# A change to a kernel

A Trainium2 kernel in raw Bass. Each change is traced through the code before it is run; then its result is given, and at the end why.

## The inputs

From the reference program:

~~~python
kernel_name = 'mk_macaron_d1_jaxref_r8_41ccc1'
~~~

The reference program's inputs, by name, type and shape:

~~~text
L0_attn_x: float32 [1, 2048, 128]
L0_attn_W_kv: float32 [128, 32]
L0_attn_g_kv: float32 [32]
L0_attn_W_kdec: float32 [32, 128]
L0_attn_W_vdec: float32 [32, 128]
L0_attn_W_q: float32 [128, 64]
L0_attn_W_qdec: float32 [64, 128]
L0_attn_W_krope: float32 [128, 512]
L0_attn_W_qrope: float32 [64, 512]
L0_attn_W_o: float32 [128, 128]
L0_ffn_Wqkv: float32 [6, 128, 3072]
L0_ffn_q_scale: float32 [6, 64]
L0_ffn_k_scale: float32 [6, 64]
L0_ffn_Wo: float32 [6, 1024, 128]
L0_ffn_ln_g: float32 [6, 128]
L0_ffn_ln_b: float32 [6, 128]
L0_ffn_W1: float32 [6, 128, 682]
L0_ffn_b1: float32 [6, 682]
L0_ffn_W2: float32 [6, 341, 128]
L0_ffn_b2: float32 [6, 128]
~~~

## The kernel

This version passes the check below. Parts that the changes do not touch are left out, as marked.

~~~python
from contextlib import ExitStack
import numpy as np
import concourse.bass as bass
from concourse import mybir
class NormBuffers:
    def __init__(self, M, V, src, xc, sq, ve, rs, dg):
        self.M, self.V, self.src, self.xc, self.sq, self.ve, self.rs, self.dg = M, V, src, xc, sq, ve, rs, dg
ALU = mybir.AluOpType
ACT = mybir.ActivationFunctionType
F32 = mybir.dt.float32
BF16 = mybir.dt.bfloat16
X = mybir.AxisListType.X
P = 128
T = 2048
TILES = T // P
DEPTH = 6
HEADS = 16
DH = 64
WIN = 32
HU = 4
UT = HEADS // HU
UNITS = TILES * UT
KEYS = P + WIN
INNER = 341
CH = [(0, 128), (128, 128), (256, 85)]
G = 4
GT = T // G
NEG = -1.0e30
LN_EPS = 1e-5
QR, KR, CD, RD = 64, 32, 8, 32
# ... lines 31 to 43 stand in the diff
    " wl_in wl_zero wl_slots lat_ready lat_sq lat_q lat_ms lat_mse lat_pow lat_diag lat_rs lat_spread lat_kv v_mm v_copied"
    " a_ready b_ready ra_ready rb_ready rope_ready"
    " q_roped sel_ready sc_ready row_max row_top row_neg row_exp ptl_ready ptl_even ptl_odd pv_part ol_copied ol_summed"
    " ol_rec ol_normed"
    " lo_tr lo_copied lo_mm lo_added"
)
def tables():
    f = np.float32
    half = np.arange(0, DH, 2, dtype=f)
    inv = (f(1.0) / (f(10000.0) ** (half / f(DH)))).astype(f)
# ... lines 54 to 56 left out
    base = ((half + f(0.4 * DH)) / f(1.4 * DH)).astype(f)
    base = np.concatenate([base, base])
    local = (np.arange(T) % P - P // 2) / (WIN // 2)
    grow = base[None, :].astype(np.float64) ** local[:, None]
    cos, sin = np.cos(fr), np.sin(fr)
    sgn = np.concatenate([-np.ones(DH // 2), np.ones(DH // 2)])
    wc = np.stack([cos * grow, cos / grow], 1)
    ws = np.stack([sin * sgn * grow, sin * sgn / grow], 1)
    wc = wc.reshape(TILES, P, 2, DH).transpose(1, 0, 2, 3)
    ws = ws.reshape(TILES, P, 2, DH).transpose(1, 0, 2, 3)
    carry = (base.astype(np.float64) ** (P / (WIN // 2)))
    carry = np.concatenate([carry, carry])[:, None]
    i, j = np.arange(P)[:, None], np.arange(P)[None, :]
    main = np.where((j <= i) & (j >= i - WIN), 0.0, NEG)
    js = np.arange(WIN)[None, :]
    side = np.where((i < WIN) & (js >= i), 0.0, NEG)
    wmask = np.stack([np.concatenate([main, np.full((P, WIN), NEG)], 1),
# ... lines 74 to 84 left out
    out = dict(ident=np.eye(P), wc=wc, ws=ws, carry=carry, wmask=wmask, causal=causal, ac=ac, as_=as_)
    return {k: np.ascontiguousarray(v, dtype=f) for k, v in out.items()}
def macaron_kernel(nc, i, c, out):
    with ExitStack() as ctx:
        def sb(name, shape, dt=F32):
            return ctx.enter_context(nc.sbuf_tensor(name, shape, dt))
        z = {n: ctx.enter_context(nc.semaphore(n)) for n in SEMAPHORES.split()}
        x_res = sb("x_res", [P, T])
        x_a = sb("x_a", [P, 1 + T + P])
        x_b = sb("x_b", [P, 1 + T])
        ident = sb("ident", [P, P])
        ident_h = sb("ident_h", [P, P], BF16)
        wmask = sb("wmask", [P, 2, KEYS], BF16)
# ... lines 98 to 101 left out
        neg_half = sb("neg_half", [P, 2 * HU])
# ... lines 103 to 105 left out
        load_input(nc, z, c, x_dram, x_res, x_a, x_b, ident, ident_h, wmask, causal, carry_f, mean_w, ones_w, neg_half, zeros)
        outer_norm(nc, z, "na", 0, x_res, x_a, ident, mean_w, ones_w, neg_half)
        window_stack(nc, z, i, c, 0, G, x_a, x_b, ident, ident_h, wmask, carry_f, mean_w, ones_w, neg_half, zeros)
        mix(nc, z, 0, x_res, x_a)
        n1 = G + DEPTH * G
        outer_norm(nc, z, "nb", n1, x_res, x_a, ident, mean_w, ones_w, neg_half)
        latent_attention(nc, z, i, c, x_res, x_a, x_b, ident, ident_h, causal, ones_w, neg_half, zeros)
        outer_norm(nc, z, "nc", n1 + G, x_res, x_a, ident, mean_w, ones_w, neg_half)
        window_stack(nc, z, i, c, 1, n1 + 2 * G, x_a, x_b, ident, ident_h, wmask, carry_f, mean_w, ones_w, neg_half, zeros)
        mix(nc, z, 1, x_res, x_a)
        store_output(nc, z, out_dram, x_res, ident)
def load_input(nc, z, c, x_dram, x_res, x_a, x_b, ident, ident_h, wmask, causal, carry_f, mean_w, ones_w, neg_half, zeros):
    with ExitStack() as st:
        x_tok = st.enter_context(nc.sbuf_tensor("x_tok", [P, TILES, P], F32))
        wmask_f = st.enter_context(nc.sbuf_tensor("wmask_f", [P, 2, KEYS], F32))
# ... lines 121 to 124 left out
        def _(sp):
            sp.dma_start(ident[:, :], c["ident"]).then_inc(z["const_in"], 16)
# ... lines 127 to 132 left out
        def _(pool):
            nc.gpsimd.memset(mean_w[:, :], 1.0 / P).then_inc(z["consts_ready"], 1)
            nc.gpsimd.memset(neg_half[:, :], -0.5).then_inc(z["x_a_ready"], 1)
            nc.gpsimd.memset(ones_w[:, :], 1.0).then_inc(z["consts_ready"], 1)
            nc.gpsimd.memset(zeros[:, :], 0.0).then_inc(z["consts_ready"], 1)
            nc.gpsimd.memset(x_a[:, :], 0.0).then_inc(z["consts_ready"], 1)
            nc.gpsimd.memset(x_b[:, 0:1], 0.0).then_inc(z["consts_ready"], 1)
# ... lines 140 to 150 left out
        def _(dve):
            dve.wait_ge(z["const_in"], 64)
            nc.vector.tensor_copy(ident_h[:, :], ident[:, :]).then_inc(z["consts_ready"], 1)
            nc.vector.tensor_copy(wmask[:, :, :], wmask_f[:, :, :]).then_inc(z["consts_ready"], 1)
            nc.vector.tensor_copy(causal[:, :], causal_f[:, :]).then_inc(z["consts_ready"], 1)
# ... lines 156 to 167 left out
        mm = pe.matmul(b.V[:, m:m + 1], b.sq(n)[:, m * P:(m + 1) * P], mean_w[:, 0:1], start=True, stop=True)
# ... lines 169 to 172 left out
def norm_centre(nc, z, dve, b, q, n):
# ... lines 174 to 177 left out
    nc.vector.tensor_tensor(b.xc(n), b.src(n), b.M, ALU.subtract).then_inc(z["ln_centred"], 1)
# ... lines 179 to 183 left out
def norm_eps(nc, z, dve, b, q, n):
# ... lines 185 to 187 left out
    nc.vector.tensor_scalar(b.ve, b.V[:, 0:GT // P], LN_EPS, None, ALU.add).then_inc(z["vare_ready"], 1)
# ... lines 189 to 193 left out
def norm_diagonal(nc, z, dve, b, ident, q, n):
# ... lines 195 to 197 left out
    nc.vector.tensor_tensor(b.dg[:, :, :], ident[:, :].unsqueeze(1).to_broadcast([P, GT // P, P]),
                            b.rs.unsqueeze(2).to_broadcast([P, GT // P, P]), ALU.mult).then_inc(z["ln_diag"], 1)
def outer_norm(nc, z, tag, q0, x_res, x_a, ident, mean_w, ones_w, neg_half):
    with ExitStack() as st:
# ... lines 202 to 204 left out
        ps = st.enter_context(nc.psum_tensor(f"{tag}_ps", [P, 2, GT], F32))
# ... lines 206 to 211 left out
        def _(pe):
            pe.wait_ge(z["consts_ready"], 8)
# ... lines 214 to 228 left out
        def _(dve):
            for n in range(G + 1):
                if n < G:
                    norm_centre(nc, z, dve, b, q0 + n, n)
                if n >= 1:
                    m = n - 1
                    norm_eps(nc, z, dve, b, q0 + m, m)
                    norm_diagonal(nc, z, dve, b, ident, q0 + m, m)
                    dve.wait_ge(z["rstd_ready"], q0 + m + 1)
                    nc.vector.tensor_tensor(x_a[:, 1 + m * GT:1 + (m + 1) * GT], b.xc(m), b.V, ALU.mult).then_inc(z["ln_scaled"], 1)
def window_stack(nc, z, i, c, k, q0, x_a, x_b, ident, ident_h, wmask, carry_f, mean_w, ones_w, neg_half, zeros):
    with ExitStack() as st:
        def sb(name, shape, dt=F32):
            return st.enter_context(nc.sbuf_tensor(f"{name}_{k}", shape, dt))
        w_qkv = sb("w_qkv", [P, 3, HEADS * DH])
        w_o = sb("w_o", [P, HEADS * DH // P, P])
# ... lines 245 to 247 left out
        qk_sc = sb("qk_sc", [P, 2, DH])
        qk_sw = sb("qk_sw", [P, 2, DH])
        wcos = sb("wcos", [P, TILES + 1, 2, DH])
        wsin = sb("wsin", [P, TILES + 1, 2, DH])
        tab_c = sb("tab_c", [P, 2, 2, DH])
        tab_s = sb("tab_s", [P, 2, 2, DH])
        xs = sb("xs", [P, 2, P])
        QK = 2 * HU * DH
        sq = sb("sq", [P, 2, QK])
        ss = sb("ss", [P, 2, 2 * HU])
        ssm = sb("ssm", [P, 2, 2 * HU])
        inv = sb("inv", [P, 2, 2 * HU])
        qn = sb("qn", [P, 2, QK])
        t1 = sb("t1", [P, 2, QK])
        t2 = sb("t2", [P, 2, QK])
        rot = sb("rot", [P, 4, QK])
# ... lines 264 to 278 stand in the diff
        fdg = sb("fdg", [P, GT // P, P])
        fsc = sb("fsc", [P, GT])
        hm = sb("hm", [P, 4, GT])
        ps = st.enter_context(nc.psum_tensor(f"ps_{k}", [P, 8, 512], F32))
        fb = NormBuffers(
            M=ps[:, 0, :], V=ps[:, 1, :], src=lambda n: f2["src"][:, n % 2, :],
            xc=lambda n: f2["xc"][:, n % 2, :], sq=lambda n: f2["sq"][:, n % 2, :],
            ve=fsmall[:, 0, :], rs=fsmall[:, 1, :], dg=fdg)
        L0 = k * DEPTH
# ... lines 288 to 294 stand in the diff
            with eng.Fori(1, TILES // 2) as pair:
                for s in range(8):
                    slot(s, pair, "steady")
            for s in range(8):
                slot(s, TILES // 2, "last")
        def clock(L, s, pair, part):
            def live(lag):
                return {"first": s >= lag, "steady": True, "last": s < lag}[part]
            def had(lag, back):
                return part != "first" or s - lag - back >= 0
            def done(lag, back=0):
                return (L + L0) * UNITS + pair * 8 + (s - lag - back + 1)
            return live, had, done
        def tile_no(L, s, pair):
            return (L + L0) * (TILES + 1) + pair * 2 + (s // UT + 1)
        def tiles_out(L, s, pair):
            return (L + L0) * TILES + pair * 2 + (s - LAG_Y - (UT - 1)) // UT + 1
        block = st.enter_context(nc.Block())
        @block.sync
        def _(sp):
            sp.dma_start(wcos[:, 0:TILES], c["wc"]).then_inc(z["const_in"], 16)
            sp.dma_start(wsin[:, 0:TILES], c["ws"]).then_inc(z["const_in"], 16)
            hf = DH // 2
            def attention_weights(L):
                sp.dma_start(w_qkv[:, :, :], i["L0_ffn_Wqkv"][bass.ds(L, 1)].rearrange("a p (t n) -> p (a t) n", t=3)).then_inc(z["wa_in"], 16)
                sp.dma_start(w_o[:, :, :], i["L0_ffn_Wo"][bass.ds(L, 1)].rearrange("a (c p) n -> p (a c) n", p=P)).then_inc(z["wa_in"], 16)
            def attention_scales(L):
                for q, name in enumerate(("L0_ffn_q_scale", "L0_ffn_k_scale")):
                    row = i[name][bass.ds(L, 1)]
                    sp.dma_start(qk_sc[:, q, :], row.to_broadcast([P, DH])).then_inc(z["wa_in"], 16)
                    sp.dma_start(qk_sw[:, q, 0:hf], row[:, hf:DH].to_broadcast([P, hf])).then_inc(z["wa_in"], 16)
                    sp.dma_start(qk_sw[:, q, hf:DH], row[:, 0:hf].to_broadcast([P, hf])).then_inc(z["wa_in"], 16)
            def feed_forward_weights(L):
                sp.dma_start(w_1[:, :], i["L0_ffn_W1"][bass.ds(L, 1)].rearrange("a p n -> p (a n)")).then_inc(z["wf_in"], 16)
                whole = 2 * P
                sp.dma_start(w_2[:, 0:2, :], i["L0_ffn_W2"][bass.ds(L, 1), 0:whole].rearrange("a (c p) n -> p (a c) n", p=P)).then_inc(z["wf_in"], 16)
                sp.dma_start(w_2[0:INNER - whole, 2, :], i["L0_ffn_W2"][bass.ds(L, 1), whole:INNER].rearrange("a p n -> p (a n)")).then_inc(z["wf_in"], 16)
                with nc.allow_non_contiguous_dma(reason="vectors onto partitions"):
                    for q, name in enumerate(("L0_ffn_ln_g", "L0_ffn_ln_b", "L0_ffn_b2")):
                        sp.dma_start(vec[:, q:q + 1], i[name][bass.ds(L, 1)].rearrange("a p -> p a")).then_inc(z["wf_in"], 16)
                    for q in range(2):
                        for m, (lo, w) in enumerate(CH):
                            b1 = i["L0_ffn_b1"][bass.ds(L, 1), q * INNER + lo:q * INNER + lo + w]
# ... lines 338 to 340 left out
            feed_forward_weights(0)
            with sp.Fori(1, DEPTH) as L:
                sp.wait_ge(z["y_ready"], (L + L0) * TILES)
                attention_weights(L)
                sp.wait_ge(z["tab_ready"], (L + L0) * (2 * TILES + 2))
                attention_scales(L)
                sp.wait_ge(z["x_a_ready"], (L + L0) * G + 1)
# ... lines 348 to 359 stand in the diff
                    flat = lambda t: t[:, bass.ds(tile, 1)].rearrange("p a q d -> p (a q) d")
                    nc.gpsimd.tensor_tensor(tab_c[:, par], flat(wcos), qk_sc[:, :, :], ALU.mult).then_inc(z["tab_ready"], 1)
                    nc.gpsimd.tensor_tensor(tab_s[:, par], flat(wsin), qk_sw[:, :, :], ALU.mult).then_inc(z["tab_ready"], 1)
                pool.wait_ge(z["wa_in"], (L + L0 + 1) * WA)
# ... lines 364 to 370 stand in the diff
                                pool.wait_ge(z["t2_ready"], 2 * done(0, 2))
                            scaled_tables(pair * 2 + (par + 1), (par + 1) % 2)
                        pool.wait_ge(z["clamped"], done(0))
# ... lines 374 to 390 stand in the diff
                        nc.gpsimd.tensor_tensor(k_car[:, m % UT], qkt[:, m % 2, 2:4, P - WIN:P], carry_f[:, 0:1].unsqueeze(2).to_broadcast([P, 2, WIN]), ALU.mult).then_inc(z["k_carried"], 1)
                slots(pool, slot)
                for n in range(G):
# ... lines 394 to 400 stand in the diff
                def slot(s, pair, part):
                    live, had, done = clock(L, s, pair, part)
                    if live(0):
                        u = s % UT
                        pe.wait_ge(z["xs_ready"], 2 * tile_no(L, s, pair))
                        if had(0, 2):
                            pe.wait_ge(z["squared"], done(0, 2))
                            pe.wait_ge(z["normed"], done(0, 2))
# ... lines 409 to 429 stand in the diff
                        for b in range(2):
                            m = wmask[:, 0 if first else 1].unsqueeze(1).to_broadcast([P, 2, KEYS])
                            pe.matmul(scores[:, b], ident_h[:, :], m, start=True, stop=False, skip_group_check=True)
                            h0 = 64 * b
                            for r in range(2):
                                q = qkt[h0:h0 + 64, n % 2, r, :]
                                pe.matmul(scores[:, b, r, 0:P], q, qkt[h0:h0 + 64, n % 2, 2 + r, :],
                                          start=False, stop=False, skip_group_check=True)
                                mm = pe.matmul(scores[0:WIN, b, r, P:KEYS], q[:, 0:WIN], k_car[h0:h0 + 64, n % UT, r, :],
                                               start=False, stop=True, skip_group_check=True)
# ... lines 440 to 457 stand in the diff
                        if not live(LAG_V):
                            mm.then_inc(z["vs_ready"], 1)
                    if live(LAG_V):
                        n = (s - LAG_V) % 8
                        if had(LAG_V, 1) and not live(LAG_P):
                            pe.wait_ge(z["v_read"], done(LAG_V, 1))
# ... lines 464 to 481 stand in the diff
                        pe.wait_ge(z["v_read"], done(LAG_O))
# ... lines 483 to 510 stand in the diff
                pe.wait_ge(z["x_b_ready"], (g + 1) * TILES)
                q1 = q0 + L * G
                def mean(n):
                    pe.wait_ge(z["sh_lo"], g * G + (n + 1))
                    pe.wait_ge(z["sh_hi"], g * G + (n + 1))
                    norm_mean(nc, z, pe, fb, mean_w, q1 + n, n)
                def up(n, m):
# ... lines 518 to 550 left out
        def _(act):
            with act.Fori(0, DEPTH) as L:
                def slot(s, pair, part):
                    live, had, done = clock(L, s, pair, part)
                    if live(0):
                        act.wait_ge(z["qk_ready"], done(0))
                        if had(0, 2):
                            act.wait_ge(z["summed"], done(0, 2))
                        nc.scalar.activation(sq[:, s % 2], ps[:, s % 2, :], ACT.Square).then_inc(z["squared"], 1)
                    if live(LAG_T):
                        n = (s - LAG_T) % 8
                        act.wait_ge(z["tr_ready"], done(LAG_T))
# ... lines 563 to 597 stand in the diff
                        act.wait_ge(z["v_read"], done(LAG_O))
                        nc.scalar.copy(v_car[P - WIN:P, n % UT], vt[P - WIN:P, n]).then_inc(z["v_carried"], 1)
                slots(act, slot)
                g = L + L0
                q1 = q0 + L * G
                def shift(n):
                    act.wait_ge(z["x_b_ready"], g * TILES + 4 * (n + 1))
                    if n >= 2:
                        act.wait_ge(z["ln_centred"], q1 + (n - 1))
                    nc.scalar.copy(f2["src"][0:64, n % 2, :], x_b[0:64, 1 + n * GT:1 + (n + 1) * GT]).then_inc(z["sh_lo"], 1)
                def gelu(n, m):
# ... lines 609 to 613 left out
                    nc.scalar.activation(f2["gl"][0:w, j % 2, :], ps[0:w, 4 + j % 2, :], ACT.Gelu,
                                         bias=vec[0:w, 6 + m:7 + m]).then_inc(z["gelu_ready"], 1)
# ... lines 616 to 622 left out
                        norm_square(nc, z, act, fb, q1 + n + 1, n + 1)
                    gelu(n, 1)
                    gelu(n, 2)
                    if n + 2 < G:
                        shift(n + 2)
        @block.vector
        def _(dve):
# ... lines 630 to 658 stand in the diff
                            dve.wait_ge(z["t1_ready"], done(0, 2))
                            dve.wait_ge(z["t2_ready"], 2 * done(0, 2))
                        ib = inv[:, s % 2].unsqueeze(2).to_broadcast([P, 2 * HU, DH])
                        nc.vector.tensor_tensor(qn[:, s % 2].rearrange("p (h d) -> p h d", d=DH),
                                                ps[:, s % 2].rearrange("p (h d) -> p h d", d=DH), ib, ALU.mult).then_inc(z["normed"], 1)
                    if live(0) and s % UT == 1:
# ... lines 665 to 688 stand in the diff
                        dve.wait_ge(z["tab_ready"], 2 * tile_no(L, s, pair))
                        if had(0, 2):
                            dve.wait_ge(z["rotated"], done(0, 2))
                        a, b = heads_qk(t2[:, s % 2]), heads_qk(qn[:, s % 2])
                        for lo, hi in ((0, hf), (hf, 0)):
                            sn = tab_s[:, par, :, lo:lo + hf].unsqueeze(2).to_broadcast([P, 2, HU, hf])
                            nc.vector.tensor_tensor(a[:, :, :, lo:lo + hf], b[:, :, :, hi:hi + hf], sn, ALU.mult).then_inc(z["t2_ready"], 1)
                def shifted(tile, par):
                    nc.vector.tensor_copy(xs[0:64, par, :], x_a[0:64, bass.ds(tile * P + 1, P)]).then_inc(z["xs_ready"], 1)
                    nc.vector.tensor_copy(xs[64:P, par, :], x_a[64:P, bass.ds(tile * P, P)]).then_inc(z["xs_ready"], 1)
                dve.wait_ge(z["x_a_ready"], (L + L0) * G + 1)
# ... lines 700 to 702 left out
                g = L + L0
                q1 = q0 + L * G
                def affine(n):
# ... lines 706 to 708 left out
                    nc.vector.scalar_tensor_tensor(fsc[:, :], fb.xc(n), vec[:, 0:1], fb.V, ALU.mult, ALU.mult).then_inc(z["ln_scaled"], 1)
# ... lines 710 to 712 left out
                    nc.vector.tensor_scalar(f2["xn"][:, n % 2, :], fsc[:, :], vec[:, 1:2], None, ALU.add).then_inc(z["ln_ready"], 1)
                def prod(n, m):
# ... lines 715 to 719 left out
                    nc.vector.scalar_tensor_tensor(hm[0:w, j % 4, :], ps[0:w, 2 + j % 2, :], vec[0:w, 3 + m:4 + m],
                                                   f2["gl"][0:w, j % 2, :], ALU.add, ALU.mult).then_inc(z["prod_ready"], 1)
                def shift(n):
                    dve.wait_ge(z["x_b_ready"], g * TILES + 4 * (n + 1))
                    if n >= 2:
                        dve.wait_ge(z["ln_centred"], q1 + (n - 1))
                    nc.vector.tensor_copy(f2["src"][64:P, n % 2, :], x_b[64:P, n * GT:(n + 1) * GT]).then_inc(z["sh_hi"], 1)
# ... lines 727 to 731 left out
                norm_diagonal(nc, z, dve, fb, ident, q1, 0)
                affine(0)
                for n in range(G):
# ... lines 735 to 741 left out
                    if n + 1 < G:
                        norm_diagonal(nc, z, dve, fb, ident, q1 + n + 1, n + 1)
# ... lines 744 to 747 left out
                    cols = slice(1 + n * GT, 1 + (n + 1) * GT)
                    nc.vector.scalar_tensor_tensor(x_a[:, cols], ps[:, 6 + n % 2, :], vec[:, 2:3], x_b[:, cols],
                                                   ALU.add, ALU.add).then_inc(z["x_a_ready"], 1)
def copy_on_pool(nc, dst, src, zeros):
    return nc.gpsimd.tensor_tensor(dst, src, zeros, ALU.add)
def mix(nc, z, k, x_res, x_a):
    with nc.Block() as block:
        @block.vector
        def _(dve):
            nc.vector.scalar_tensor_tensor(x_res[:, :], x_a[:, 1:1 + T], 0.5, x_res[:, :], ALU.mult, ALU.add).then_inc(z["mixed"], 1)
def store_output(nc, z, out_dram, x_res, ident):
# ... lines 759 to 782 left out
def latent_attention(nc, z, i, c, x_res, x_a, x_b, ident, ident_h, causal, ones_w, neg_half, zeros):
    VW = CD + 1
    with ExitStack() as st:
        def sb(name, shape, dt=F32):
            return st.enter_context(nc.sbuf_tensor(name, shape, dt))
# ... lines 788 to 822 left out
        ps = st.enter_context(nc.psum_tensor("ps_l", [P, 8, 512], F32))
        scale = 1.0 / float(np.sqrt(np.float32(QD)))
# ... lines 825 to 865 left out
        def _(pool):
# ... lines 867 to 882 left out
            def pair_slots(pair, b):
# ... lines 884 to 887 left out
                for h in range(2):
                    nc.gpsimd.tensor_tensor(vp[:, b, h, :, 0:VW], vall[:, :, bass.ds(pair * 2 + h, 1), :].rearrange("p t a d -> p t (a d)"),
                                            zeros[:, 0:VW].unsqueeze(1).to_broadcast([P, TILES, VW]), ALU.add).then_inc(z["wl_slots"], 1)
            def keys(pair, b):
                for n in range(G):
                    pool.wait_ge(z["ra_ready"], pair * len(items) + (G + n + 1))
                    pool.wait_ge(z["rb_ready"], pair * len(items) + (G + n + 1))
                    nc.gpsimd.tensor_tensor(kT[:, b, n * GT:(n + 1) * GT], ra[:, n % 2, :], rb[:, n % 2, :], ALU.add).then_inc(z["rope_ready"], 1)
# ... lines 896 to 903 left out
        def _(pe):
            pe.wait_ge(z["wl_in"], WL)
            pe.wait_ge(z["wl_zero"], WZ - 2)
            for n in range(G):
                cols = slice(1 + n * GT, 1 + (n + 1) * GT)
# ... lines 909 to 912 left out
                pe.matmul(ps[0:QR, 1, :], wl_q[:, :], x_a[:, cols], start=True, stop=True).then_inc(z["lat_ready"], 1)
# ... lines 914 to 932 left out
            def rope(pair, j, half):
                w, n = items[j]
                first = isinstance(pair, int)
                cols = slice(1 + n * GT, 1 + (n + 1) * GT)
# ... lines 937 to 955 left out
            def scores(pair, b, y):
# ... lines 957 to 977 left out
            def strips_sum(pair, x):
                w = 32 * min(4, rows[x][1] + 1)
                pe.wait_ge(z["ol_copied"], pair * len(rows) + (x + 1))
                pe.matmul(ps[:, 6, P + x * VW:P + (x + 1) * VW], osb[0:w, x % 2, :], sel[0:w, :], start=True, stop=True,
                          skip_group_check=True).then_inc(z["ol_summed"], 1)
# ... lines 983 to 1025 left out
        def _(act):
            for n in range(G):
# ... lines 1028 to 1031 left out
                nc.scalar.copy(qc[:, n * GT:(n + 1) * GT], ps[0:QR, 1, :]).then_inc(z["lat_q"], 1)
            def exps(pair, y):
# ... lines 1034 to 1037 left out
                nc.scalar.activation(prow[:, y % RX, 0:width(y)], ps[:, y % 4, 0:width(y)],
                                     ACT.Exp, bias=rng[:, x % RX:x % RX + 1], scale=scale).then_inc(z["row_exp"], 1)
            def turned(pair, y):
# ... lines 1041 to 1043 left out
                nc.scalar.copy(ptl[:, y % 4, 0:width(y)], ps[:, 4 + y % 2, 0:width(y)]).then_inc(z["ptl_even"], 1)
# ... lines 1045 to 1057 left out
        def _(dve):
            for n in range(G):
                cols = slice(n * GT, (n + 1) * GT)
# ... lines 1061 to 1063 left out
                nc.vector.tensor_scalar(lms[:, :], ps[:, 2, 0:GT // P], RMS_EPS, None, ALU.add).then_inc(z["lat_mse"], 1)
# ... lines 1065 to 1067 left out
                nc.vector.tensor_tensor(ldg, ident[:, :].unsqueeze(1).to_broadcast([P, GT // P, P]),
                                        lrs[:, :].unsqueeze(2).to_broadcast([P, GT // P, P]), ALU.mult).then_inc(z["lat_diag"], 1)
# ... lines 1070 to 1073 left out
                nc.vector.scalar_tensor_tensor(kvc[:, cols], ps[0:KR, 0, :], g_kv[:, 0:1], lrb, ALU.mult, ALU.mult).then_inc(z["lat_kv"], 1)
# ... lines 1075 to 1078 left out
            nc.vector.tensor_reduce(sel[:, :], ident[:, :].rearrange("p (j c) -> p c j", j=4)[:, 0:VW, :], X, ALU.add).then_inc(z["sel_ready"], 1)
            nc.vector.memset(lrec[:, :, :], 0.0).then_inc(z["ol_normed"], 1)
            dve.wait_ge(z["wl_zero"], WZ)
            def rope(pair, b, j, half):
                w, n = items[j]
                cols = slice(n * GT, (n + 1) * GT)
                if half == "a":
# ... lines 1086 to 1092 left out
                    nc.vector.tensor_tensor(ra[:, j % 2, :], ps[:, 7, :], ac[:, cols], ALU.mult).then_inc(z["ra_ready"], 1)
                else:
                    dve.wait_ge(z["b_ready"], pair * len(items) + (j + 1))
                    nc.vector.tensor_tensor(rb[:, j % 2, :], ps[:, 7, :], as_[:, cols], ALU.mult).then_inc(z["rb_ready"], 1)
                    if w == "q":
                        dve.wait_ge(z["ra_ready"], pair * len(items) + (j + 1))
                        dve.wait_ge(z["rb_ready"], pair * len(items) + (j + 1))
                        for h in range(2):
                            hp = slice(64 * h, 64 * h + 64)
                            nc.vector.tensor_tensor(qm[hp, b, h, cols], ra[hp, j % 2, :], rb[hp, j % 2, :], ALU.add).then_inc(z["q_roped"], 1)
            def maxima(pair, y):
# ... lines 1104 to 1107 left out
                nc.vector.tensor_reduce(rpm[:, x % RX, m:m + 1], ps[:, y % 4, 0:width(y)], X, ALU.max).then_inc(z["row_max"], 1)
# ... lines 1109 to 1113 left out
                nc.vector.tensor_reduce(rmx[:, x % RX:x % RX + 1], rpm[:, x % RX, 0:m + 1], X, ALU.max).then_inc(z["row_top"], 1)
# ... lines 1115 to 1117 left out
                nc.vector.tensor_scalar(rng[:, x % RX:x % RX + 1], rmx[:, x % RX:x % RX + 1], -scale, None, ALU.mult).then_inc(z["row_neg"], 1)
# ... lines 1119 to 1129 left out
            def norm(pair):
# ... lines 1131 to 1133 left out
                nc.vector.reciprocal(lrec[:, :, :], both[:, :, :, CD:VW].rearrange("p h t a -> p h (t a)")).then_inc(z["ol_rec"], 1)
                dve.wait_ge(z["ol_rec"], pair + 1)
                nc.vector.tensor_tensor(oall[:, :, bass.ds(pair * 2 * CD, 2 * CD)].rearrange("p t (h d) -> p h t d", h=2), both[:, :, :, 0:CD],
                                        lrec[:, :, :].unsqueeze(3).to_broadcast([P, 2, TILES, CD]), ALU.mult).then_inc(z["ol_normed"], 1)
# ... lines 1138 to 1155 left out
            for n in range(G):
                cols = slice(n * GT, (n + 1) * GT)
# ... lines 1158 to 1160 left out
                nc.vector.tensor_tensor(x_res[:, cols], ps[:, 2 + n % 2, :], x_res[:, cols], ALU.add).then_inc(z["lo_added"], 1)
# ... lines 1162 to 1180 left out
~~~

## The check

Each version is built for the chip and then run in the instruction-level simulator with its race detector on. The run must end, and the outputs must be finite and agree with the reference within bounds. A version can fail by a data race, a semaphore race, a deadlock, NaN or inf, wrong values, a read of memory that it has not written, or a refusal by the build. The simulator fills memory that was never written with NaN and refuses most reads of bytes that still belong to an earlier tile.

## Change 1, to the kernel above

~~~diff
--- before.py
+++ after.py
@@ -31,13 +31,13 @@
 QD = CD + RD
 RMS_EPS = 1e-6
 PAIRS = HEADS // 2
-LAG_V, LAG_T, LAG_S, LAG_P, LAG_O, LAG_OT, LAG_Y = 1, 2, 3, 4, 5, 6, 7
+LAG_R, LAG_V, LAG_T, LAG_S, LAG_P, LAG_O, LAG_Y = 1, 1, 2, 3, 4, 5, 6
 WA, WF = 16 * 8, 16 * 12
 SEMAPHORES = (
     "const_in consts_ready x_in wa_in wf_in"
     " xs_ready tab_ready qk_ready squared summed clamped inv_ready normed t1_ready t2_ready rotated"
-    " tr_ready tr_read s_ready k_carried maxed centred exped pt_ready pt_copied pt_read v_ready vs_ready v_read"
-    " o_ready v_carried recip_ready o_normed ot_ready ot_read y_ready x_b_ready"
+    " tr_ready tr_read s_ready k_carried maxed negated exped recip_ready weighted pt_ready pt_copied pt_read v_ready vs_ready v_read"
+    " o_ready v_carried ot_read y_ready x_b_ready"
     " sh_lo sh_hi mean_ready ln_centred ln_squared var_ready vare_ready pow_ready ln_diag rstd_ready ln_scaled ln_ready"
     " up_ready gelu_ready prod_ready down_ready x_a_ready"
     " xt_ready x_res_ready mixed out_t_ready out_ready stored"
@@ -264,15 +264,14 @@
         qkt = sb("qkt", [P, 2, 4, P])
         k_car = sb("k_car", [P, UT, 2, WIN])
         mx = sb("mx", [P, 2, HU])
-        cen = sb("cen", [P, 2, HU, KEYS])
+        nmx = sb("nmx", [P, 2, HU])
+        sums = sb("sums", [P, 2, HU])
         prob = sb("prob", [P, 2, HU, KEYS])
         pt = sb("pt", [P, 2, HU, P])
         pts = sb("pts", [P, 2, HU, WIN])
-        AW = DH + 1
-        vt = sb("vt", [P, 8, HU, AW])
-        v_car = sb("v_car", [P, UT, HU, AW])
+        vt = sb("vt", [P, 8, HU, DH])
+        v_car = sb("v_car", [P, UT, HU, DH])
         rec = sb("rec", [P, 2, HU])
-        on = sb("on", [P, 2, HU * DH])
         ots = sb("ots", [P, 8, 2, P])
         f2 = {n: sb("f" + n, [P, 2, GT]) for n in ("src", "xc", "sq", "xn", "gl")}
         fsmall = sb("fsmall", [P, 2, GT // P])
@@ -288,7 +287,6 @@
         side = ps[:, 6, 256:256 + HU * WIN]
         heads_qk = lambda t: t.rearrange("p (q h d) -> p q h d", q=2, h=HU)
         scores = ps[:, 2:4, 0:2 * KEYS].rearrange("p b (r j) -> p b r j", r=2)
-        by_bank = lambda t: t.rearrange("p (r b) j -> p b r j", b=2)
         def slots(eng, slot):
             for s in range(8):
                 slot(s, 0, "first")
@@ -348,12 +346,11 @@
                 feed_forward_weights(L)
         @block.gpsimd
         def _(pool):
-            nc.gpsimd.memset(vt[:, :, :, :], 1.0).then_inc(z["consts_ready"], 1)
             nc.gpsimd.memset(k_car[:, :, :, :], 0.0).then_inc(z["consts_ready"], 1)
             nc.gpsimd.memset(v_car[:, :, :, :], 0.0).then_inc(z["consts_ready"], 1)
             nc.gpsimd.memset(wcos[:, TILES], 0.0).then_inc(z["consts_ready"], 1)
             nc.gpsimd.memset(wsin[:, TILES], 0.0).then_inc(z["consts_ready"], 1)
-            pool.wait_ge(z["consts_ready"], 8 + 5 * (k + 1))
+            pool.wait_ge(z["consts_ready"], 8 + 4 * (k + 1))
             pool.wait_ge(z["const_in"], 64 + 32 * (k + 1))
             with pool.Fori(0, DEPTH) as L:
                 def scaled_tables(tile, par):
@@ -364,7 +361,7 @@
                 scaled_tables(0, 0)
                 def slot(s, pair, part):
                     live, had, done = clock(L, s, pair, part)
-                    r2, r4, par = s % 2, s % 4, s // UT
+                    r2, par = s % 2, s // UT
                     if live(0):
                         if s % UT == 1:
                             if had(0, 2):
@@ -374,17 +371,20 @@
                         if had(0, 2):
                             pool.wait_ge(z["normed"], done(0, 2))
                         nc.gpsimd.tensor_tensor(inv[:, r2], ssm[:, r2], neg_half[:, 0:2 * HU], ALU.pow).then_inc(z["inv_ready"], 1)
+                    if live(LAG_R):
+                        n = (s - LAG_R) % 8
+                        pool.wait_ge(z["t1_ready"], done(LAG_R))
+                        pool.wait_ge(z["t2_ready"], 2 * done(LAG_R))
+                        if had(LAG_R, 4):
+                            pool.wait_ge(z["tr_ready"], done(LAG_R, 4))
+                        nc.gpsimd.tensor_tensor(rot[:, n % 4], t1[:, n % 2], t2[:, n % 2], ALU.add).then_inc(z["rotated"], 1)
+                    if live(0):
                         pool.wait_ge(z["normed"], done(0))
                         pool.wait_ge(z["tab_ready"], 2 * tile_no(L, s, pair))
                         if had(0, 2):
                             pool.wait_ge(z["rotated"], done(0, 2))
                         cb = tab_c[:, par].unsqueeze(2).to_broadcast([P, 2, HU, DH])
                         nc.gpsimd.tensor_tensor(heads_qk(t1[:, r2]), heads_qk(qn[:, r2]), cb, ALU.mult).then_inc(z["t1_ready"], 1)
-                        pool.wait_ge(z["t1_ready"], done(0))
-                        pool.wait_ge(z["t2_ready"], 2 * done(0))
-                        if had(0, 4):
-                            pool.wait_ge(z["tr_ready"], done(0, 4))
-                        nc.gpsimd.tensor_tensor(rot[:, r4], t1[:, r2], t2[:, r2], ALU.add).then_inc(z["rotated"], 1)
                     if live(LAG_S):
                         m = (s - LAG_S) % 8
                         pool.wait_ge(z["s_ready"], done(LAG_S))
@@ -394,7 +394,7 @@
                     norm_rstd(nc, z, pool, fb, neg_half, q0 + L * G + n, n)
         @block.tensor
         def _(pe):
-            pe.wait_ge(z["consts_ready"], 8 + 5 * (k + 1))
+            pe.wait_ge(z["consts_ready"], 8 + 4 * (k + 1))
             with pe.Fori(0, DEPTH) as L:
                 pe.wait_ge(z["wa_in"], (L + L0 + 1) * WA)
                 pe.wait_ge(z["x_a_ready"], (L + L0) * G + 1)
@@ -409,21 +409,29 @@
                         pe.matmul(ps[:, s % 2, :], xs[:, s // UT, :], w_qkv[:, 0:2, u * 256:(u + 1) * 256],
                                   start=True, stop=True).then_inc(z["qk_ready"], 1)
                     if live(LAG_T):
-                        bank = 4 + (3 * s) % 2
                         pe.wait_ge(z["rotated"], done(LAG_T))
-                        if had(LAG_P, 1):
-                            pe.wait_ge(z["pt_read"], done(LAG_P, 1))
-                        elif had(LAG_T, 2):
-                            pe.wait_ge(z["tr_read"], done(LAG_T, 2))
+                        if had(LAG_T, 1):
+                            pe.wait_ge(z["tr_read"], done(LAG_T, 1))
                         for m in range(4):
-                            mm = pe.transpose(ps[:, bank, m * P:(m + 1) * P],
+                            mm = pe.transpose(ps[:, 4, m * P:(m + 1) * P],
                                               rot[:, (s - LAG_T) % 4, m * P:(m + 1) * P], ident[:, :])
                         mm.then_inc(z["tr_ready"], 1)
+                    if live(LAG_Y) and (s - LAG_Y) % UT == UT - 1:
+                        pe.wait_ge(z["ot_read"], done(LAG_Y))
+                        if live(LAG_S):
+                            pe.wait_ge(z["exped"], done(LAG_S, 1))
+                        else:
+                            pe.wait_ge(z["exped"], (L + L0 + 1) * UNITS)
+                        base = (s - LAG_Y - (UT - 1)) % 8
+                        for m in range(2 * UT):
+                            mm = pe.matmul(ps[:, 2, 384:512], w_o[:, m, :], ots[:, base + m // 2, m % 2, :],
+                                           start=(m == 0), stop=(m == 2 * UT - 1))
+                        mm.then_inc(z["y_ready"], 1)
                     if live(LAG_S):
                         n = (s - LAG_S) % 8
                         pe.wait_ge(z["tr_read"], done(LAG_S))
                         if had(LAG_S, 1):
-                            pe.wait_ge(z["centred"], done(LAG_S, 1))
+                            pe.wait_ge(z["exped"], done(LAG_S, 1))
                         if had(LAG_S, UT):
                             pe.wait_ge(z["k_carried"], done(LAG_S, UT))
                         first = part == "first" and n < UT
@@ -440,18 +448,13 @@
                         mm.then_inc(z["s_ready"], 1)
                     if live(LAG_P):
                         n = (s - LAG_P) % 8
-                        bank = 4 + (3 * s + 1) % 2
-                        pe.wait_ge(z["exped"], done(LAG_P))
-                        if had(LAG_OT, 1):
-                            pe.wait_ge(z["ot_read"], done(LAG_OT, 1))
-                        else:
-                            pe.wait_ge(z["tr_read"], done(LAG_T, 1))
+                        pe.wait_ge(z["weighted"], done(LAG_P))
                         if part != "last" or s <= LAG_V:
                             pe.wait_ge(z["v_read"], done(LAG_V, 1))
                         if had(LAG_P, 1):
                             pe.wait_ge(z["pt_read"], done(LAG_P, 1))
                         for h in range(HU):
-                            mm = pe.transpose(ps[:, bank, h * P:(h + 1) * P], prob[:, n % 2, h, 0:P], ident[:, :])
+                            mm = pe.transpose(ps[:, 5, h * P:(h + 1) * P], prob[:, n % 2, h, 0:P], ident[:, :])
                         mm.then_inc(z["pt_ready"], 1)
                         for h in range(HU):
                             mm = pe.transpose(side[0:WIN, h * WIN:(h + 1) * WIN], prob[0:WIN, n % 2, h, P:KEYS], ident[0:WIN, 0:WIN])
@@ -464,18 +467,6 @@
                         mm = pe.matmul(ps[:, 6, 0:256], xs[:, n // UT, :], w_qkv[:, 2, (n % UT) * 256:(n % UT + 1) * 256],
                                        start=True, stop=True)
                         mm.then_inc(z["v_ready"], 1)
-                    yt = live(LAG_Y) and (s - LAG_Y) % UT == UT - 1
-                    if yt:
-                        pe.wait_ge(z["ot_read"], done(LAG_Y))
-                        if part != "last" or s <= LAG_O:
-                            pe.wait_ge(z["o_normed"], done(LAG_O, 1))
-                        else:
-                            pe.wait_ge(z["o_normed"], (L + L0 + 1) * UNITS)
-                        base = (s - LAG_Y - (UT - 1)) % 8
-                        for m in range(2 * UT):
-                            mm = pe.matmul(ps[:, 7, 384:512], w_o[:, m, :], ots[:, base + m // 2, m % 2, :],
-                                           start=(m == 0), stop=(m == 2 * UT - 1))
-                        mm.then_inc(z["y_ready"], 1)
                     if live(LAG_O):
                         n = (s - LAG_O) % 8
                         pe.wait_ge(z["pt_read"], done(LAG_O))
@@ -483,28 +474,16 @@
                         if had(LAG_O, UT - 1):
                             pe.wait_ge(z["v_carried"], done(LAG_O, UT - 1))
                         if had(LAG_O, 1):
-                            pe.wait_ge(z["o_normed"], done(LAG_O, 1))
-                        if had(LAG_Y, 1) and (s - LAG_Y - 1) % UT == UT - 1:
-                            pe.wait_ge(z["x_b_ready"], tiles_out(L, s - 1, pair))
-                        for h in range(HU):
-                            o = ps[:, 7, h * AW:(h + 1) * AW]
-                            pe.matmul(o, pt[:, n % 2, h, :], vt[:, n, h, :], start=True, stop=False, skip_group_check=True)
-                            mm = pe.matmul(o[0:WIN], pts[P - WIN:P, n % 2, h, :], v_car[P - WIN:P, n % UT, h, :],
-                                           start=False, stop=True, skip_group_check=True, tile_position=(P - WIN, 0))
+                            pe.wait_ge(z["ot_read"], done(LAG_O, 1))
+                        def head(h):
+                            return ps[64 * (h % 2):64 * (h % 2) + 64, 7, h // 2 * P:(h // 2 + 1) * P]
+                        for r in range(HU // 2):
+                            for h in (2 * r, 2 * r + 1):
+                                pe.matmul(head(h), vt[:, n, h, :], pt[:, n % 2, h, :], start=True, stop=False, skip_group_check=True)
+                            for h in (2 * r, 2 * r + 1):
+                                mm = pe.matmul(head(h)[:, 0:WIN], v_car[P - WIN:P, n % UT, h, :], pts[P - WIN:P, n % 2, h, :],
+                                               start=False, stop=True, skip_group_check=True, tile_position=(P - WIN, 64 * (h % 2)))
                         mm.then_inc(z["o_ready"], 1)
-                    if live(LAG_OT):
-                        n = (s - LAG_OT) % 8
-                        bank = 4 + (3 * s + 2) % 2
-                        pe.wait_ge(z["o_normed"], done(LAG_OT))
-                        if live(LAG_T):
-                            pe.wait_ge(z["tr_read"], done(LAG_T))
-                        elif s <= LAG_P:
-                            pe.wait_ge(z["pt_read"], done(LAG_P, 1))
-                        else:
-                            pe.wait_ge(z["ot_read"], done(LAG_OT, 2))
-                        for m in range(2):
-                            mm = pe.transpose(ps[:, bank, m * P:(m + 1) * P], on[:, n % 2, m * P:(m + 1) * P], ident[:, :])
-                        mm.then_inc(z["ot_ready"], 1)
                 slots(pe, slot)
                 g = L + L0
                 pe.wait_ge(z["wf_in"], (g + 1) * WF)
@@ -563,35 +542,38 @@
                         if had(LAG_T, 2):
                             act.wait_ge(z["s_ready"], done(LAG_T, 2))
                             act.wait_ge(z["k_carried"], done(LAG_T, 2))
-                        nc.scalar.copy(qkt[:, n % 2].rearrange("p a t -> p (a t)"), ps[:, 4 + (3 * s) % 2, :]).then_inc(z["tr_read"], 1)
+                        nc.scalar.copy(qkt[:, n % 2].rearrange("p a t -> p (a t)"), ps[:, 4, :]).then_inc(z["tr_read"], 1)
                     if live(LAG_P):
                         n = (s - LAG_P) % 8
                         act.wait_ge(z["pt_ready"], done(LAG_P))
                         if had(LAG_P, 2):
                             act.wait_ge(z["o_ready"], done(LAG_P, 2))
-                        nc.scalar.copy(pt[:, n % 2].rearrange("p a t -> p (a t)"), ps[:, 4 + (3 * s + 1) % 2, :]).then_inc(z["pt_copied"], 1)
+                        nc.scalar.copy(pt[:, n % 2].rearrange("p a t -> p (a t)"), ps[:, 5, :]).then_inc(z["pt_copied"], 1)
                         if live(LAG_V):
                             act.wait_ge(z["v_ready"], done(LAG_V))
                         else:
                             act.wait_ge(z["vs_ready"], (L + L0) * (LAG_P - LAG_V) + (s - LAG_V + 1))
                         nc.scalar.copy(pts[P - WIN:P, n % 2].rearrange("p a t -> p (a t)"), side[0:WIN]).then_inc(z["pt_read"], 1)
+                    if live(LAG_S):
+                        n = (s - LAG_S) % 8
+                        act.wait_ge(z["negated"], done(LAG_S))
+                        if had(LAG_S, 2):
+                            act.wait_ge(z["pt_ready"], done(LAG_S, 2))
+                            act.wait_ge(z["pt_read"], done(LAG_S, 2))
+                        for h in range(HU):
+                            e = nc.scalar.activation(prob[:, n % 2, h, :], scores[:, h % 2, h // 2, :], ACT.Exp, scale=float(DH) ** 0.5,
+                                                     bias=nmx[:, n % 2, h:h + 1], accum_out=sums[:, n % 2, h:h + 1])
+                        e.then_inc(z["exped"], 1)
                     if live(LAG_V):
                         n = (s - LAG_V) % 8
                         act.wait_ge(z["v_ready"], done(LAG_V))
                         if had(LAG_V, 7):
                             act.wait_ge(z["v_carried"], done(LAG_V, 7))
                         nc.scalar.copy(vt[:, n, :, 0:DH], ps[:, 6, 0:256].rearrange("p (h d) -> p h d", h=HU)).then_inc(z["v_read"], 1)
-                    if live(LAG_OT):
-                        n = (s - LAG_OT) % 8
-                        act.wait_ge(z["ot_ready"], done(LAG_OT))
-                        nc.scalar.copy(ots[:, n].rearrange("p a t -> p (a t)"), ps[:, 4 + (3 * s + 2) % 2, 0:256]).then_inc(z["ot_read"], 1)
-                    if live(LAG_S):
-                        n = (s - LAG_S) % 8
-                        act.wait_ge(z["centred"], done(LAG_S))
-                        if had(LAG_S, 2):
-                            act.wait_ge(z["pt_ready"], done(LAG_S, 2))
-                            act.wait_ge(z["pt_read"], done(LAG_S, 2))
-                        nc.scalar.activation(prob[:, n % 2], cen[:, n % 2], ACT.Exp, scale=float(DH) ** 0.5).then_inc(z["exped"], 1)
+                    if live(LAG_O):
+                        n = (s - LAG_O) % 8
+                        act.wait_ge(z["o_ready"], done(LAG_O))
+                        nc.scalar.copy(ots[:, n].rearrange("p a t -> p (a t)"), ps[:, 7, 0:2 * P]).then_inc(z["ot_read"], 1)
                     if live(LAG_O):
                         n = (s - LAG_O) % 8
                         act.wait_ge(z["o_ready"], done(LAG_O))
@@ -630,29 +612,41 @@
             with dve.Fori(0, DEPTH) as L:
                 def slot(s, pair, part):
                     live, had, done = clock(L, s, pair, part)
+                    if live(LAG_P):
+                        n = (s - LAG_P) % 8
+                        dve.wait_ge(z["exped"], done(LAG_P))
+                        if had(LAG_P, 2):
+                            dve.wait_ge(z["weighted"], done(LAG_P, 2))
+                        nc.vector.reciprocal(rec[:, n % 2], sums[:, n % 2]).then_inc(z["recip_ready"], 1)
+                        dve.wait_ge(z["recip_ready"], done(LAG_P))
+                        nc.vector.tensor_tensor(prob[:, n % 2], prob[:, n % 2], rec[:, n % 2].unsqueeze(2).to_broadcast([P, HU, KEYS]),
+                                                ALU.mult).then_inc(z["weighted"], 1)
                     if live(0):
                         dve.wait_ge(z["squared"], done(0))
                         if had(0, 2):
                             dve.wait_ge(z["clamped"], done(0, 2))
                         nc.vector.tensor_reduce(ss[:, s % 2], sq[:, s % 2].rearrange("p (h d) -> p h d", d=DH), X, ALU.add).then_inc(z["summed"], 1)
-                    if live(LAG_S):
-                        n = (s - LAG_S) % 8
-                        dve.wait_ge(z["s_ready"], done(LAG_S))
-                        if had(LAG_S, 2):
-                            dve.wait_ge(z["centred"], done(LAG_S, 2))
-                        m = mx[:, n % 2].rearrange("p (r b) -> p b r", b=2)
-                        nc.vector.tensor_reduce(m, scores, X, ALU.max).then_inc(z["maxed"], 1)
-                    if live(0):
                         dve.wait_ge(z["summed"], done(0))
                         if had(0, 2):
                             dve.wait_ge(z["inv_ready"], done(0, 2))
                         nc.vector.tensor_scalar(ssm[:, s % 2], ss[:, s % 2], 1e-24, None, ALU.max).then_inc(z["clamped"], 1)
                     if live(LAG_S):
+                        n = (s - LAG_S) % 8
+                        dve.wait_ge(z["s_ready"], done(LAG_S))
+                        if had(LAG_S, 2):
+                            dve.wait_ge(z["negated"], done(LAG_S, 2))
+                        m = mx[:, n % 2].rearrange("p (r b) -> p b r", b=2)
+                        nc.vector.tensor_reduce(m, scores, X, ALU.max).then_inc(z["maxed"], 1)
+                    if live(LAG_Y) and (s - LAG_Y) % UT == UT - 1:
+                        dve.wait_ge(z["y_ready"], tiles_out(L, s, pair))
+                        tile = pair * 2 + (s - LAG_Y - (UT - 1)) // UT
+                        cols = bass.ds(tile * P + 1, P)
+                        nc.vector.tensor_tensor(x_b[:, cols], ps[:, 2, 384:512], x_a[:, cols], ALU.add).then_inc(z["x_b_ready"], 1)
+                    if live(LAG_S):
                         dve.wait_ge(z["maxed"], done(LAG_S))
                         if had(LAG_S, 2):
                             dve.wait_ge(z["exped"], done(LAG_S, 2))
-                        nc.vector.tensor_tensor(by_bank(cen[:, n % 2]), scores, m.unsqueeze(3).to_broadcast([P, 2, 2, KEYS]),
-                                                ALU.subtract).then_inc(z["centred"], 1)
+                        nc.vector.tensor_scalar(nmx[:, n % 2], mx[:, n % 2], -float(DH) ** 0.5, None, ALU.mult).then_inc(z["negated"], 1)
                     if live(0):
                         dve.wait_ge(z["inv_ready"], done(0))
                         if had(0, 2):
@@ -665,24 +659,6 @@
                         if had(0, 2):
                             dve.wait_ge(z["v_ready"], done(0, 2))
                         shifted(pair * 2 + (s // UT + 1), (s // UT + 1) % 2)
-                    yt = live(LAG_Y) and (s - LAG_Y) % UT == UT - 1
-                    if live(LAG_O):
-                        n = (s - LAG_O) % 8
-                        dve.wait_ge(z["o_ready"], done(LAG_O))
-                        if had(LAG_O, 2):
-                            dve.wait_ge(z["o_normed"], done(LAG_O, 2))
-                        o = ps[:, 7, 0:HU * AW].rearrange("p (h d) -> p h d", d=AW)
-                        nc.vector.reciprocal(rec[:, n % 2], o[:, :, DH]).then_inc(z["recip_ready"], 1)
-                        dve.wait_ge(z["recip_ready"], done(LAG_O))
-                        if had(LAG_O, 2):
-                            dve.wait_ge(z["ot_ready"], done(LAG_O, 2))
-                        nc.vector.tensor_tensor(on[:, n % 2].rearrange("p (h d) -> p h d", d=DH), o[:, :, 0:DH],
-                                                rec[:, n % 2].unsqueeze(2).to_broadcast([P, HU, DH]), ALU.mult).then_inc(z["o_normed"], 1)
-                    if yt:
-                        dve.wait_ge(z["y_ready"], tiles_out(L, s, pair))
-                        tile = pair * 2 + (s - LAG_Y - (UT - 1)) // UT
-                        cols = bass.ds(tile * P + 1, P)
-                        nc.vector.tensor_tensor(x_b[:, cols], ps[:, 7, 384:512], x_a[:, cols], ALU.add).then_inc(z["x_b_ready"], 1)
                     if live(0):
                         par, hf = s // UT, DH // 2
                         dve.wait_ge(z["normed"], done(0))
~~~

### Trace

1. Hunks in order.
 - Constants: `LAG_R`=1 is new, `LAG_OT` goes, `LAG_Y` 7→6. Semaphores `centred`, `o_normed`, `ot_ready` go; `negated`, `weighted` come; `recip_ready` moves.
 - Buffers: `cen`, `on`, `by_bank` go; `nmx`, `sums` come; `vt`/`v_car` lose their ones column.
 - Pool: the `vt` memset goes, the constant count becomes 8+4(k+1), and `rot` lags one slot.
 - PE: transposes fixed to bank 4, prob transposes to bank 5, y to bank 2 columns 384:512, o computed transposed in bank 7.
 - ACT: four Exp with `accum_out` from PSUM, and a copy of bank 7 into `ots`.
 - DVE: reciprocal and weighting of `prob`, `nmx`, the x_b add from bank 2.

2. Constants count. `load_input` shows five Pool increments and three DVE increments, so 8. Each stack now adds `k_car`, `v_car`, `wcos`, `wsin`, so 12 and then 16; Pool and PE both wait 8+4(k+1). Does anything still need the ones in `vt`? Column `DH` no longer exists, and `vt[:, n, :, 0:DH]` is filled whole by `v_read` before o, which waits `v_read` done(LAG_O). Nothing is read unwritten.

3. Pool at lag 1. At pair 0, s=1: rot takes n=0, waits t1_ready 1 and t2_ready 2, writes rot[0]. Then t1 for unit 1 writes t1[1]. At s=2, rot writes rot[1] from t1[1]; t1 for unit 2 waits rotated done(0,2)=1, already produced at s=1. In "last", s=0, pair 8: done(1)=64, live since s<1. For rot[n%4] at s=5 (unit 4): had(1,4) true, waits tr_ready 1, which PE gives at s=2. Can `scaled_tables` at s%4==1 overwrite `tab_c` under t1 of unit s-2? Slot s-1 waited t1_ready for unit s-2, and the DVE half is held by `t2_ready, 2 * done(0, 2)`. Ordered.

4. Transposes, bank 4. PE at slot s waits rotated for unit s-2 (Pool slot s-1) and tr_read for unit s-3 (ACT slot s-1). The ACT copy into `qkt` keeps its s_ready and k_carried waits for unit s-4. Bank 5: `pt_read` done(LAG_P,1) stands before the next write, and pt_copied precedes pt_read on strict-FIFO ACT. Bank 6 keeps its waits, and LAG_V and LAG_P are unchanged.

5. y arithmetic at LAG_Y=6. (s-6)%4==3 gives s=1 and 5; "first" needs s≥6, so none. Pair 1, s=1: ot_read 4, base 0, tiles_out 2-2+1=1, tile 0. s=5: ot_read 8, base 4, tiles_out 2, tile 1. Pair 8: s=1 gives 15, s=5 gives 16. Sixteen tiles, counts agree. `ots[0]` is rewritten by unit 8 at slot 13, behind o_ready of unit 8, issued after y at slot 9.

6. Bank 2 is now shared by scores (columns 0:320) and y (384:512). Three engines touch it.
 - PE y against ACT Exp: `exped` done(LAG_S,1) at pair 1, s=1 is 6, the unit just before the coming scores. At pair 8, s=5, the wait is for all UNITS.
 - Does the scores start clear y? By the Trainium skill's PSUM page, `first_mm` clears bits over the bank but leaves data, and y's eight matmuls precede scores in queue order. The sum is complete, so clearing bits harms nothing.
 - DVE reading y against PE writing scores of the same slot: DVE passes `s_ready` done(LAG_S) for its maximum first. Next-slot scores wait `exped` of this unit, which waits `negated`, which is issued on DVE after the x_b add.
 - DVE reading y against ACT Exp: ACT waits that same `negated`. DVE is FIFO, so the x_b add is finished. At pair 8, s=5 there are no scores and all Exp are done.

 The removed `x_b_ready` wait is thus replaced by this chain. FFN use of bank 2 waits x_b_ready for all tiles, and the next layer waits x_a_ready.

7. Softmax. Head h=2r+b; PE writes scores[:, b, r]; ACT reads `scores[:, h % 2, h // 2, :]`, and mx is viewed "(r b)". Consistent. `-float(DH) ** 0.5` parses as -(8.0), so Exp gets 8s-8mx. A masked value is about -8e30, finite, giving 0. Side columns of rows 32 to 127 are covered by the mask matmul. Each sum holds a term of about 1, so the reciprocal is finite. Bias is a [P,1] SBUF operand and PSUM is a legal ACT source. Does `accum_out` overwrite `sums`? The ScalarE tables page describes an accumulator output along the free dim; the Trainium skill does not say more on carry-over, so a small doubt stays.

8. Reuse of `prob`, `sums`, `rec`, `nmx`. Exp of unit u+2 waits pt_ready and pt_read for u; PE transposed u only after `weighted`, so DVE is finished with both. `nmx` waits exped two back, `mx` waits negated two back, `rec` waits weighted two back. In-engine reads after writes have waits: maxed before nmx, recip_ready before the multiply. Only the last Exp increments `exped`; ACT FIFO covers the other three.

9. o in bank 7. vt [128,64] stationary with pt [128,128] moving gives [64,128] = d by query, right for pt holding keys on partitions. The corner is v_car [32,64] with pts [32,32] into columns 0:32. For r=0 the starts touch quadrants 0-1 (h=0) and 2-3 (h=1), so the second does not clear the first's bits; both corners add; only then does h=2 start and clear. The order holds up. Tile rows start at 96 and columns at 0 or 64, matching operand and output partitions. The main matmul names no position, yet the scores matmuls also leave row 64 unnamed; column 64 inference is a slight build doubt. Output head(h) lands at partition 64(h%2)+d, block h//2, which is what transposing `on` gave, so `w_o[:, m, :]` still matches. ACT copies [P,256] after o_ready and PE rewrites after ot_read one back.

10. Deadlock, slot s. DVE begins with exped of unit s-4, ACT slot s-1. ACT: square, tr copy, then P copies need pt_ready and v_ready of this slot; PE reaches V after `weighted`, which is DVE's first item. PE scores need tr_read from ACT slot s-1. Exp needs `negated`, which needs s_ready and y_ready, both before P on PE. DVE's later inv_ready needs Pool, whose rot waits only t2 of unit s-1, DVE slot s-1. PE o needs pt_read and ot_read from ACT slot s-1. No edge points forward, and "last" s=4 and s=5 merely drop parts. Does any printed wait still use a removed name? `o_normed`, `ot_ready` and `centred` vanish with their waits; `ln_centred` is separate. Left-out lines are not judged.

11. Weighing. No fault was found. The riskiest new access is DVE's read of `ps[:, 2, 384:512]` beside scores and Exp in bank 2; it is closed by `s_ready` ahead of it and by `act.wait_ge(z["negated"], done(LAG_S))` after it. Residual doubt sits in `accum_out` and the column-64 tile. The forecast is a pass.

Verdict before the run: it passes the check (chance of passing: 85 in 100).

### Result

The version passed the check.

## Why change 1 passed

A near version failed with a data race:

~~~text
PsumBankConflict: PSUM bank conflict (core 0): DVE READ(ps_0) and the earlier PE WRITE(ps_0) both use PSUM bank 7, partitions 0-31, and nothing orders them: the earlier instruction is PE instruction #252 and engine DVE is only synchronized with PE instructions through #249.
Prior Instruction I-1133 :  PE Matmult out=[dt.float32@ps_0_set+3712:[[4096, 64], [1, 128]]] in=[dt.float32@pt_0_set+256:[[1024, 128], [1, 128]], dt.float32@vt_0_set+1152:[[2048, 128], [1, 64]]] start_tensor_calc=True stop_tensor_calc=False tile_size=(128, 64) tile_position=(0, 0) 
[cut]
~~~

From that version to this one (the hunks that bear on the fault; one other is left out):

~~~diff
--- before.py
+++ after.py
@@ -418,4 +417,15 @@
                                               rot[:, (s - LAG_T) % 4, m * P:(m + 1) * P], ident[:, :])
                         mm.then_inc(z["tr_ready"], 1)
+                    if live(LAG_Y) and (s - LAG_Y) % UT == UT - 1:
+                        pe.wait_ge(z["ot_read"], done(LAG_Y))
+                        if live(LAG_S):
+                            pe.wait_ge(z["exped"], done(LAG_S, 1))
+                        else:
+                            pe.wait_ge(z["exped"], (L + L0 + 1) * UNITS)
+                        base = (s - LAG_Y - (UT - 1)) % 8
+                        for m in range(2 * UT):
+                            mm = pe.matmul(ps[:, 2, 384:512], w_o[:, m, :], ots[:, base + m // 2, m % 2, :],
+                                           start=(m == 0), stop=(m == 2 * UT - 1))
+                        mm.then_inc(z["y_ready"], 1)
                     if live(LAG_S):
                         n = (s - LAG_S) % 8
@@ -458,12 +468,4 @@
                                        start=True, stop=True)
                         mm.then_inc(z["v_ready"], 1)
-                    yt = live(LAG_Y) and (s - LAG_Y) % UT == UT - 1
-                    if yt:
-                        pe.wait_ge(z["ot_read"], done(LAG_Y))
-                        base = (s - LAG_Y - (UT - 1)) % 8
-                        for m in range(2 * UT):
-                            mm = pe.matmul(ps[:, 7, 384:512], w_o[:, m, :], ots[:, base + m // 2, m % 2, :],
-                                           start=(m == 0), stop=(m == 2 * UT - 1))
-                        mm.then_inc(z["y_ready"], 1)
                     if live(LAG_O):
                         n = (s - LAG_O) % 8
@@ -474,13 +476,12 @@
                         if had(LAG_O, 1):
                             pe.wait_ge(z["ot_read"], done(LAG_O, 1))
-                        if had(LAG_Y, 1) and (s - LAG_Y - 1) % UT == UT - 1:
-                            pe.wait_ge(z["x_b_ready"], tiles_out(L, s - 1, pair))
                         def head(h):
                             return ps[64 * (h % 2):64 * (h % 2) + 64, 7, h // 2 * P:(h // 2 + 1) * P]
-                        for h in range(HU):
-                            pe.matmul(head(h), vt[:, n, h, :], pt[:, n % 2, h, :], start=True, stop=False, skip_group_check=True)
-                        for h in range(HU):
-                            mm = pe.matmul(head(h)[:, 0:WIN], v_car[P - WIN:P, n % UT, h, :], pts[P - WIN:P, n % 2, h, :],
-                                           start=False, stop=True, skip_group_check=True, tile_position=(P - WIN, 64 * (h % 2)))
+                        for r in range(HU // 2):
+                            for h in (2 * r, 2 * r + 1):
+                                pe.matmul(head(h), vt[:, n, h, :], pt[:, n % 2, h, :], start=True, stop=False, skip_group_check=True)
+                            for h in (2 * r, 2 * r + 1):
+                                mm = pe.matmul(head(h)[:, 0:WIN], v_car[P - WIN:P, n % UT, h, :], pts[P - WIN:P, n % 2, h, :],
+                                               start=False, stop=True, skip_group_check=True, tile_position=(P - WIN, 64 * (h % 2)))
                         mm.then_inc(z["o_ready"], 1)
                 slots(pe, slot)
@@ -637,4 +638,10 @@
                         m = mx[:, n % 2].rearrange("p (r b) -> p b r", b=2)
                         nc.vector.tensor_reduce(m, scores, X, ALU.max).then_inc(z["maxed"], 1)
+                    if live(LAG_Y) and (s - LAG_Y) % UT == UT - 1:
+                        dve.wait_ge(z["y_ready"], tiles_out(L, s, pair))
+                        tile = pair * 2 + (s - LAG_Y - (UT - 1)) // UT
+                        cols = bass.ds(tile * P + 1, P)
+                        nc.vector.tensor_tensor(x_b[:, cols], ps[:, 2, 384:512], x_a[:, cols], ALU.add).then_inc(z["x_b_ready"], 1)
+                    if live(LAG_S):
                         dve.wait_ge(z["maxed"], done(LAG_S))
                         if had(LAG_S, 2):
@@ -653,10 +660,4 @@
                             dve.wait_ge(z["v_ready"], done(0, 2))
                         shifted(pair * 2 + (s // UT + 1), (s // UT + 1) % 2)
-                    yt = live(LAG_Y) and (s - LAG_Y) % UT == UT - 1
-                    if yt:
-                        dve.wait_ge(z["y_ready"], tiles_out(L, s, pair))
-                        tile = pair * 2 + (s - LAG_Y - (UT - 1)) // UT
-                        cols = bass.ds(tile * P + 1, P)
-                        nc.vector.tensor_tensor(x_b[:, cols], ps[:, 7, 384:512], x_a[:, cols], ALU.add).then_inc(z["x_b_ready"], 1)
                     if live(0):
                         par, hf = s // UT, DH // 2
~~~

The easiest place to break is the y result, which shares a PSUM bank with another PE output while DVE adds it into `x_b`. Here y sits in `ps[:, 2, 384:512]`. The DVE add stands before the `nmx` operation that increments `negated`. ACT's Exp waits for `negated`, and the next scores wait for `exped`. Before the add, DVE has also passed `s_ready` for that slot's scores, so the add is ordered on both sides; at pair 8, s=5, there are no scores left to order against. Before y is written, `exped` covers the earlier Exp reads.

The near version kept y in bank 7. In its slot PE issued y and then the o matmuls, while DVE waited only for `y_ready`. The message's operands decode to `vt` slot 4, head 2 (`vt` offset 1152 = 4·256+128, output 3712 = 7·512+128), that is s=1 of a pair from 1 on, first unit 4 at pair 1. #249 is likely y's last matmul and #252 the third o matmul. The `x_b_ready` wait came only in the next slot's o. In the kernel before the change the same sharing was safe, because DVE waited for `o_ready` before the add; that wait left with the normalisation.

The rule is from the message and the PSUM page: two engines on one bank and quadrant must be ordered.

The near version also issued all four starts first. By the PSUM page, head 2's start clears head 0's bits, so head 0's corner would overwrite; the paired loop prevents it.

The trace in hindsight. The forecast was right. Step 6 decided it: it follows the bank 2 chain through `s_ready`, `negated` and `exped` on both sides of the add. Step 9 closes the other risk, the order of starts in bank 7.

Step 10 is false in "whose rot waits only t2 of unit s-1": rot also waits for `t1_ready` of unit s-1 and, where `had(LAG_R, 4)`, for `tr_ready` of unit s-5. All of these come from earlier slots, and `inv` precedes rot on Pool, so its conclusion stands.

The pass settles, for build and simulator, the doubts on `accum_out` carry-over in step 7 and the unnamed column 64 in step 9. It settles neither for the chip. No step rested on left-out lines.

To carry over. When a change moves an engine's reads of a shared PSUM bank to another engine, list the waits that left with them and check that each remaining read of that bank is still ordered against the PE writes issued after its producer. Where groups share a bank and quadrant, also check that each group finishes before the next start.
